# A change to a kernel

A Trainium2 kernel in raw Bass. Each change is traced through the code before it is run; then its result is given, and at the end why.

## The reference

~~~python
import numpy as np
import jax
import jax.numpy as jnp
def _softmax(x, axis=-1):
    return jax.nn.softmax(x, axis=axis)
def _gelu(x):
    return jax.nn.gelu(x, approximate=True)
def _silu(x):
    return jax.nn.silu(x)
def _sigmoid(x):
    return jax.nn.sigmoid(x)
def _layernorm(x, axis=-1, eps=1e-05):
    m = jnp.mean(x, axis=axis, keepdims=True)
    v = jnp.var(x, axis=axis, keepdims=True)
    return (x - m) / jnp.sqrt(v + eps)
def _scatter_add(tgt, idx, src, axis=0):
    return tgt.at[idx].add(src)
def _segment_sum(src, seg, n):
    return jax.ops.segment_sum(src, seg, n)
kernel_name = 'mk_adaln_d1_jaxref_r4_b2f533'
def setup_inputs(seed: int=0):
    np.random.seed(seed)
    _w = jnp.asarray
    def _L0_attn_setup():
        import jax, jax.numpy as jnp
        import numpy as np
        D_MODEL = 256
        NUM_HEADS = 16
        D_K = D_MODEL // NUM_HEADS
        THETA = 10000.0
        NEG_INF = -1000000000.0
        def _rope(x, positions):
            half = D_K // 2
            inv_freq = 1.0 / THETA ** (jnp.arange(0, D_K, 2, dtype=jnp.float32) / D_K)
            angles = positions.astype(jnp.float32)[:, None] * inv_freq
            cos, sin = (jnp.cos(angles), jnp.sin(angles))
            xe = x[..., 0::2]
            xo = x[..., 1::2]
            re = xe * cos - xo * sin
            ro = xe * sin + xo * cos
            return jnp.stack([re, ro], axis=-1).reshape(x.shape).astype(x.dtype)
        key = jax.random.key(seed)
        ks = jax.random.split(key, 5)
        sigma = np.sqrt(2.0 / (D_MODEL + D_MODEL))
        x = jax.random.normal(ks[0], (2, 512, D_MODEL), dtype=jnp.float32)
        mk = lambda k: (sigma * jax.random.normal(k, (D_MODEL, D_MODEL))).astype(jnp.float32)
        return {'x': x, 'Wq': mk(ks[1]), 'bq': jnp.zeros((D_MODEL,), jnp.float32), 'Wk': mk(ks[2]), 'bk': jnp.zeros((D_MODEL,), jnp.float32), 'Wv': mk(ks[3]), 'bv': jnp.zeros((D_MODEL,), jnp.float32), 'Wo': mk(ks[4]), 'bo': jnp.zeros((D_MODEL,), jnp.float32), 'token_positions': jnp.arange(512, dtype=jnp.int64) if jax.config.jax_enable_x64 else jnp.arange(512, dtype=jnp.int32)}
    _L0_attn_in = _L0_attn_setup()
    def _L0_ffn_setup():
        import jax, jax.numpy as jnp
        import numpy as np
        B, S, D = (4, 512, 256)
        E, F = (8, 1024)
        key = jax.random.key(seed)
        ks = jax.random.split(key, 5)
        x = jax.random.normal(ks[0], (B, S, D), dtype=jnp.float32)
        switch_w = jax.random.normal(ks[1], (D, E), dtype=jnp.float32) * D ** (-0.5)
        switch_b = jnp.zeros((E,), dtype=jnp.float32)
        w1 = jax.random.normal(ks[2], (E, D, F), dtype=jnp.float32) * D ** (-0.5)
        b1 = jnp.zeros((E, F), dtype=jnp.float32)
        w2 = jax.random.normal(ks[3], (E, F, D), dtype=jnp.float32) * F ** (-0.5)
        b2 = jnp.zeros((E, D), dtype=jnp.float32)
        return {'x': x, 'switch_w': switch_w, 'switch_b': switch_b, 'w1': w1, 'b1': b1, 'w2': w2, 'b2': b2}
    _L0_ffn_in = _L0_ffn_setup()
    _L0_c = _w((lambda *s: np.random.randn(*s).astype(np.float32) * 0.05)(8, 256))
    _L0_wmod = _w((lambda *s: np.random.randn(*s).astype(np.float32) * 0.05)(256, 6 * 256) * 256 ** (-0.5))
    _d = {'L0_attn_x': _L0_attn_in['x'], 'L0_attn_Wq': _L0_attn_in['Wq'], 'L0_attn_bq': _L0_attn_in['bq'], 'L0_attn_Wk': _L0_attn_in['Wk'], 'L0_attn_bk': _L0_attn_in['bk'], 'L0_attn_Wv': _L0_attn_in['Wv'], 'L0_attn_bv': _L0_attn_in['bv'], 'L0_attn_Wo': _L0_attn_in['Wo'], 'L0_attn_bo': _L0_attn_in['bo'], 'L0_attn_token_positions': _L0_attn_in['token_positions'], 'L0_ffn_switch_w': _L0_ffn_in['switch_w'], 'L0_ffn_switch_b': _L0_ffn_in['switch_b'], 'L0_ffn_w1': _L0_ffn_in['w1'], 'L0_ffn_b1': _L0_ffn_in['b1'], 'L0_ffn_w2': _L0_ffn_in['w2'], 'L0_ffn_b2': _L0_ffn_in['b2'], 'L0_c': _L0_c, 'L0_wmod': _L0_wmod}
    _x0 = _d['L0_attn_x']
    _d['L0_attn_x'] = jax.random.normal(jax.random.fold_in(jax.random.key(seed), 1), (8, 512, 256), dtype=_x0.dtype)
    del _x0
    return _d
def reference(L0_attn_x, L0_attn_Wq, L0_attn_bq, L0_attn_Wk, L0_attn_bk, L0_attn_Wv, L0_attn_bv, L0_attn_Wo, L0_attn_bo, L0_attn_token_positions, L0_ffn_switch_w, L0_ffn_switch_b, L0_ffn_w1, L0_ffn_b1, L0_ffn_w2, L0_ffn_b2, L0_c, L0_wmod):
    def _L0_attn_ref(x, Wq, bq, Wk, bk, Wv, bv, Wo, bo, token_positions):
        import jax, jax.numpy as jnp
        import numpy as np
        D_MODEL = 256
        NUM_HEADS = 16
        D_K = D_MODEL // NUM_HEADS
        THETA = 10000.0
        NEG_INF = -1000000000.0
        def _rope(x, positions):
            half = D_K // 2
            inv_freq = 1.0 / THETA ** (jnp.arange(0, D_K, 2, dtype=jnp.float32) / D_K)
            angles = positions.astype(jnp.float32)[:, None] * inv_freq
            cos, sin = (jnp.cos(angles), jnp.sin(angles))
            xe = x[..., 0::2]
            xo = x[..., 1::2]
            re = xe * cos - xo * sin
            ro = xe * sin + xo * cos
            return jnp.stack([re, ro], axis=-1).reshape(x.shape).astype(x.dtype)
        B, S, D = x.shape
        Q = x @ Wq.T + bq
        K = x @ Wk.T + bk
        V = x @ Wv.T + bv
        def split_heads(t):
            return t.reshape(B, S, NUM_HEADS, D_K).transpose(0, 2, 1, 3)
        Q, K, V = (split_heads(Q), split_heads(K), split_heads(V))
        pos = jnp.arange(S)
        Q = _rope(Q, pos)
        K = _rope(K, pos)
        scale = 1.0 / jnp.sqrt(jnp.float32(D_K))
        scores = jnp.einsum('bhqd,bhkd->bhqk', Q, K) * scale
        causal = jnp.tril(jnp.ones((S, S), dtype=bool))
        scores = jnp.where(causal, scores, NEG_INF)
        weights = jax.nn.softmax(scores, axis=-1)
        attn = jnp.einsum('bhqk,bhkd->bhqd', weights, V)
        concat = attn.transpose(0, 2, 1, 3).reshape(B, S, D)
        return concat @ Wo.T + bo
    def _L0_ffn_ref(x, switch_w, switch_b, w1, b1, w2, b2):
        import jax, jax.numpy as jnp
        import numpy as np
        B, S, D = (4, 512, 256)
        E, F = (8, 1024)
        b, s, d = x.shape
        t = x.reshape(-1, d)
        logits = t @ switch_w + switch_b
        route_prob = jax.nn.softmax(logits, axis=-1)
        route_prob_max = jnp.max(route_prob, axis=-1)
        routes = jnp.argmax(route_prob, axis=-1)
        out = jnp.zeros_like(t)
        n_experts = w1.shape[0]
        for e in range(n_experts):
            h = jax.nn.gelu(t @ w1[e] + b1[e])
            y = h @ w2[e] + b2[e]
            mask = (routes == e)[:, None]
            out = jnp.where(mask, y, out)
        out = out * route_prob_max[:, None]
        return out.reshape(b, s, d)
    x = L0_attn_x
    mod = (_silu(L0_c) @ L0_wmod).reshape(L0_c.shape[0], 6, 1, -1)
    sa, ca, ga, sb, cb, gb = (mod[:, 0], mod[:, 1], mod[:, 2], mod[:, 3], mod[:, 4], mod[:, 5])
    ga = (2 * (ga >= 0) - 1) * jnp.maximum(jnp.abs(ga), 0.25)
    gb = (2 * (gb >= 0) - 1) * jnp.maximum(jnp.abs(gb), 0.25)
    h = _layernorm(x, axis=-1) * (1 + ca) + sa
    x = x + ga * _L0_attn_ref(h, L0_attn_Wq, L0_attn_bq, L0_attn_Wk, L0_attn_bk, L0_attn_Wv, L0_attn_bv, L0_attn_Wo, L0_attn_bo, L0_attn_token_positions)
    h = _layernorm(x, axis=-1) * (1 + cb) + sb
    x = x + gb * _L0_ffn_ref(h, L0_ffn_switch_w, L0_ffn_switch_b, L0_ffn_w1, L0_ffn_b1, L0_ffn_w2, L0_ffn_b2)
    return x
_drawn_inputs = setup_inputs
def setup_inputs(seed=0):
    import zlib
    import numpy as np
    out = dict(_drawn_inputs(seed))
    spreads = {'L0_attn_bq': (0.0, 0.8),
     'L0_attn_bk': (0.0, 2.0),
     'L0_attn_bv': (0.0, 0.314),
     'L0_attn_bo': (0.0, 0.313),
     'L0_ffn_switch_b': (0.0, 0.426),
     'L0_ffn_b1': (0.0, 0.8),
     'L0_ffn_b2': (0.0, 0.8)}
    factors = {}
    for name, (base, spread) in spreads.items():
        noise = np.random.default_rng([zlib.crc32(name.encode()), seed]).standard_normal(out[name].shape)
        drawn = base * np.exp(spread * noise) if base else spread * noise
        out[name] = jnp.asarray(drawn.astype(out[name].dtype))
    for name, factor in factors.items():
        out[name] = (out[name] * factor).astype(out[name].dtype)
    return out
~~~

## The kernel

This version passes the check below. Parts that the changes do not touch are left out, as marked.

~~~python
import concourse.bass as bass
from concourse import mybir
from contextlib import ExitStack, nullcontext
from math import prod
F32 = mybir.dt.float32
F16 = mybir.dt.float16
BF16 = mybir.dt.bfloat16
I32 = mybir.dt.int32
ALU = mybir.AluOpType
ACT = mybir.ActivationFunctionType
AX = mybir.AxisListType
B, S, D = 8, 512, 256
H = 16
DK = D // H
P = 128
QT = S // P
NT = B * QT
KC = D // P
E, F = 8, 1024
NSLOT_T = NT + E
# ... lines 21 to 24 left out
HW = 64
NEG = -1.0e30
ROUND = 1.5 * 2.0 ** 23
SCALE = 1.0 / DK ** 0.5
# ... lines 29 to 34 stand in the diff
        n = min(2, S // length(blk)) if length(blk) * 2 <= S else 1
        for first in range(0, 2, n):
            for j in range(2):
                out.append((blk, first, n, j))
    return out
MAX_SHOTS = shots(lambda qt: P * (qt + 1))
EXP_SHOTS = shots(lambda kb: S - P * kb)
# ... lines 42 to 44 left out
def ge(eng, sem, count):
    if isinstance(count, int) and count <= 0:
        return
    eng.wait_ge(sem, count)
def build(nc, x, wq, bq, wk, bk, wv, bv, wo, bo, switch_w, switch_b, w1, b1, w2, b2, c, wmod,
          rope_cos, rope_sin, out):
    with ExitStack() as whole:
        sems = {}
        def sem(name):
# ... lines 54 to 61 stand in the diff
        logits = sb("logits", [P, NT, E])
        mod_t = sb("mod_t", [P, 6 * KC, B])
# ... lines 64 to 96 stand in the diff
        def bank(name):
            return ctx.enter_context(nc.psum_tensor(name, [P, 512], F32))
# ... lines 99 to 121 left out
        gated = sb("gated", [P, D])
# ... lines 123 to 144 left out
        mod_m = prob[0:B, 1, 2560:2560 + 2 * D].rearrange("p (g d) -> p g d", g=2)
        BR = 4 * D // 64
# ... lines 147 to 153 stand in the diff
        w_loaded, wo_loaded, mod_loaded, c_loaded = sem("w_loaded"), sem("wo_loaded"), sem("mod_loaded"), sem("c_loaded")
        bias_loaded, rope_loaded = sem("bias_loaded"), sem("rope_loaded")
        bias_spread = sem("bias_spread")
        masks_done = sem("masks_done")
# ... lines 158 to 163 stand in the diff
        xt_ps, ht_done, qk_ps, v_ps = sem("xt_ps"), sem("ht_done"), sem("qk_ps"), sem("v_ps")
        rope_done, rot_done, hi_done, lo_done = (sem("rope_done"), sem("rot_done"), sem("hi_done"),
                                                 sem("lo_done"))
# ... lines 167 to 199 left out
        def _(sp):
# ... lines 201 to 217 left out
            sp.dma_start(gates_dram.rearrange("g (b d) -> b g d", b=B), mod_r).then_inc(gates_saved, 16)
            sp.wait_ge(gates_saved, 16)
            sp.dma_start(gate_a[:, :, :].rearrange("p b d -> p (b d)"), gates_dram[0].partition_broadcast(P)).then_inc(gates_loaded, 16)
# ... lines 221 to 223 left out
            def swap_xr(b, half, k):
                sp.wait_ge(x1_done, QT * (b - 1))
# ... lines 226 to 231 stand in the diff
                    load_xs(2 * k + half + 1, 1 - half)
                    swap_xr(2 * k + half, half, k)
# ... lines 234 to 236 left out
            for half in range(2):
                b = B - 2 + half
                sp.wait_ge(x1_done, QT * (b + 1))
# ... lines 240 to 245 stand in the diff
            nc.gpsimd.memset(ident16[:, :], 0.0).then_inc(masks_done, 1)
            nc.gpsimd.memset(ident_b[:, :], 0.0).then_inc(masks_done, 1)
            nc.gpsimd.memset(causal[:, :, :], 0.0).then_inc(masks_done, 1)
            pool.wait_ge(masks_done, 4)
            for m in (ident, ident16, ident_b):
# ... lines 251 to 267 left out
            def rotate(T, par, t):
# ... lines 269 to 271 left out
                nc.gpsimd.tensor_tensor(rot[:, :], rot_a[:, :], rot_b[:, :], ALU.add).then_inc(rot_done, 1)
# ... lines 273 to 297 left out
        def _(pe):
            mm = nc.tensor.matmul
# ... lines 300 to 349 left out
            def q_transposes(T, par, t, ps):
                pe.wait_ge(hi_done, 2 * T + 2)
# ... lines 352 to 363 left out
            def max_scores(V, par, g, s):
                qt, first, n, j = MAX_SHOTS[s]
# ... lines 366 to 372 left out
                for m in range(n):
                    mm(ps_max[j][:, m * L:(m + 1) * L], q_t[:, par, 2 * g + first + m, qt * P:(qt + 1) * P],
                       k_t[:, par, j, 2 * g + first + m, 0:L], start=(m == 0), stop=False,
                       skip_group_check=True)
                o = ps_max[j][:, 0:n * L].rearrange("p (m l) -> p m l", m=n)[:, :, L - P:L]
                mm(o, ident_b[:, :], causal[:, 0:n, :], start=False, stop=True,
                   skip_group_check=True).then_inc(max_ps, 1)
# ... lines 380 to 388 left out
            def scores(U, par, g, s):
                kb, first, n, j = EXP_SHOTS[s]
# ... lines 391 to 395 left out
                for m in range(n):
                    last = mm(ps_sc[j][:, m * L:(m + 1) * L], k_t[:, par, j, 2 * g + first + m, kb * P:(kb + 1) * P],
                              q_t[:, par, 2 * g + first + m, kb * P:S], start=(m == 0), stop=(m == n - 1),
                              skip_group_check=True)
# ... lines 400 to 507 left out
        def _(act):
# ... lines 509 to 539 left out
            def exps(U, half, s):
                kb, first, n, j = EXP_SHOTS[s]
# ... lines 542 to 587 left out
        def _(dve):
            done = [0]
            def link(ins):
                done[0] += 1
                ins.then_inc(setup_chain, 1)
                dve.wait_ge(setup_chain, done[0])
# ... lines 594 to 604 left out
            def zeros(par):
                for j in range(2):
                    rows = slice(HW * (1 - j), HW * (2 - j))
# ... lines 608 to 642 left out
            def rope(T, t, ps=ps_b):
# ... lines 644 to 648 left out
                b2 = rot_b[:, :].rearrange("p (h d two) -> p h d two", two=2, d=DK // 2)
# ... lines 650 to 664 left out
            def keep_kt(T, par, t, ps=ps_a):
                dve.wait_ge(aug_ps, 2 * T + 2)
                nc.vector.tensor_copy(k_t[HW:P, par, 1, :, t * P:(t + 1) * P],
                                      ps[HW:P, :].bitcast(F16).rearrange("p (m q) -> p m q", q=P)).then_inc(kt2_kept, 1)
            def maxima(V, half, s):
                qt, first, n, j = MAX_SHOTS[s]
# ... lines 671 to 675 left out
            def negated(V, half, par, g):
                dve.wait_ge(max_done, NSHOT * V + NSHOT)
                q_v = q_aug[:, par, :, :].rearrange("p t (h w) -> p t h w", w=HW)
                nc.vector.tensor_scalar(q_v[:, :, HG * g:HG * (g + 1), 3 * DK], row_max[:, half, :, :],
                                        -1.0, None, ALU.mult).then_inc(negmax_done, 1)
            def divide(W, par, g):
# ... lines 682 to 685 left out
                nc.vector.tensor_tensor(att[:, par, :, HG * DK * g:HG * DK * (g + 1)].rearrange("p t (c d) -> p t c d", c=HG),
                                        sums[:, :, :, 0:DK], recip[:, :, :, None].to_broadcast([P, QT, HG, DK]),
                                        ALU.mult).then_inc(att_done, 1)
            def residual(X, b, par, t, load_count):
                if t == 0:
                    dve.wait_ge(xr_loaded[par], load_count)
                dve.wait_ge(o_ps, X + 1)
                gate = gate_a[:, b, :] if isinstance(b, int) else gate_a[:, bass.ds(b, 1), :].rearrange("p b d -> p (b d)")
                nc.vector.tensor_tensor(gated[:, :], ps_nd[:, KC * P:KC * P + D], gate, ALU.mult).then_inc(gated_done, 1)
                dve.wait_ge(gated_done, X + 1)
                nc.vector.tensor_tensor(xr[:, par, t, :], xr[:, par, t, :], gated[:, :], ALU.add).then_inc(x1_done, 1)
# ... lines 697 to 731 left out
            def unit(i, n):
# ... lines 733 to 763 left out
                if has(i, n + LEAD + 1):
                    with when(dve, i, n + LEAD + 1):
# ... lines 766 to 768 left out
                        modulate(T + 1, bass.ds(b_t, 1))
                if has_t:
                    with when(dve, i, n + LEAD):
                        keep_kt(T, *place(n + LEAD))
            all_units(dve, unit)
# ... lines 774 to 781 stand in the diff
        def bank(name):
            return ctx.enter_context(nc.psum_tensor(name, [P, 512], F32))
        x1 = sb("x1", [P, 2, QT, D])
        rows = sb("rows", [P, 2, QT, 2 * D], F16)
# ... lines 786 to 798 left out
        ps_logit, ps_rank, ps_token = bank("ps_logit"), bank("ps_rank"), bank("ps_token")
# ... lines 800 to 803 left out
        iota_i = sb("iota_i", [P, NSLOT_T])
        ecmp = sb("ecmp", [P, NSLOT_T, E])
        ahead = sb("ahead", [P, P])
        ones = sb("ones", [P, P])
        small = sb("small", [P, 512])
        top, denom, prob_max, first = (small[:, n * NT:(n + 1) * NT] for n in range(4))
        tiles_of, tiles_a, tiles_b, start_of = (small[:, 128 + n * E:128 + (n + 1) * E] for n in range(4))
# ... lines 811 to 817 stand in the diff
        in_row = h_t[:, :, :, :].rearrange("p a c s -> p (a c s)").bitcast(F16)[:, 0:NT * P].rearrange("p (t r) -> p t r", r=P)
        spare = x1[:, :, :, :].rearrange("p a t d -> p (a t d)").bitcast(F16)
        in_tile = spare[:, 0:NT * NSLOT_T].rearrange("p (t j) -> p t j", j=NSLOT_T)
# ... lines 821 to 828 stand in the diff
        rows_stored = [sem("c_rows_stored0"), sem("c_rows_stored1")]
        raw_loaded, raw_scaled, w_hi_done, w_lo_done = ([sem(f"{n}{c}") for c in range(4)] for n in
                                                        ("raw_loaded", "raw_scaled", "w_hi_done", "w_lo_done"))
        half_set, gate_done, gate_saved = sem("c_half_set"), sem("c_gate_done"), sem("c_gate_saved")
        slots_found = sem("c_slots_found")
# ... lines 834 to 839 left out
        hi_done, lo_done, logit_kept = sem("c_hi_done"), sem("c_lo_done"), sem("c_logit_kept")
# ... lines 841 to 871 left out
        def _(sp):
            for b in range(2):
                sp.dma_start(x1[:, b, :, :], x1_v[b]).then_inc(x1_loaded[b], 16)
            sp.dma_start(b2_f[:, :], b2.rearrange("e (c p) -> (e c) p", p=P)).then_inc(b2_split_in, 16)
            sp.dma_start(sw[:, :, :], switch_w.rearrange("(c p) e -> p c e", p=P)).then_inc(small_in, 16)
            sp.dma_start(sw_b[:, :], switch_b.partition_broadcast(P)).then_inc(small_in, 16)
            sp.dma_start(b1_nat[:, :], b1.rearrange("e (f p) -> (e f) p", p=P)).then_inc(small_in, 16)
# ... lines 879 to 881 left out
            for n in range(3):
                sp.dma_start(b2_parts[n:n + 1, :].rearrange("a (r p) -> a r p", p=P), b2_s[:, n, :]).then_inc(b2_spread, 16)
            def next_chunk(e, c):
                sp.wait_ge(w_lo_done[c], e + 1)
# ... lines 886 to 892 stand in the diff
                    sp.wait_ge(xh, QT * (b + 1))
                    sp.dma_start(x1[:, u, :, :], x1_v[b + 2]).then_inc(x1_loaded[u], 16)
                if not isinstance(b, int) or b:
                    store_rows(b - 1, 1 - u)
                    e, half = before(i, u)
                    for c in (2 * half, 2 * half + 1):
                        next_chunk(e, c)
            batches(sp, step)
            store_rows(B - 1, 1)
# ... lines 902 to 908 stand in the diff
                    next_chunk(e, c)
            sp.wait_ge(gate_saved, 16)
            sp.wait_ge(b2_spread, 48)
            for u in range(2):
                sp.wait_ge(rows_stored[u], 16 * (B // 2))
# ... lines 914 to 922 stand in the diff
            def low_half(e, c, scaled_before):
                pool.wait_ge(raw_scaled[c], scaled_before + 1)
                nc.gpsimd.tensor_tensor(chunk(w1_lo, w2_lo, e, c), staged(c), chunk(w1_hi, w2_hi, e, c),
                                        ALU.subtract).then_inc(w_lo_done[c], 1)
            def step(i, u):
                if not (last(i) and u):
                    rstd_of(2 * i + u + 1)
                low_half(i, 2 * u + 1, i)
# ... lines 931 to 938 left out
            nc.gpsimd.memset(ahead[:, :], 1.0).then_inc(iotas, 1)
            pool.wait_ge(iotas, 9)
            nc.gpsimd.affine_select(out=ahead[:, :], in_=ahead[:, :], compare_op=ALU.is_gt, fill=0.0, base=0,
                                    pattern=[[1, P]], channel_multiplier=-1).then_inc(iotas, 1)
            rstd_of(0)
            batches(pool, step)
            with pool.Fori(E // 2, E - 1) as e:
                for c in range(W_CHUNKS):
# ... lines 947 to 955 stand in the diff
        def _(pe):
            mm = nc.tensor.matmul
            pe.wait_ge(small_in, 48)
            nc.tensor.transpose(ps_rank[:, 0:E * F // P], b1_nat[:, :], ident[0:E * F // P, 0:E * F // P]).then_inc(b1_ps, 1)
            def normed(b):
                for t in range(QT):
                    pe.wait_ge(xh, QT * b + t + 1)
                    for k in range(KC):
                        done = nc.tensor.transpose(ps_xt[k][:, t * P:(t + 1) * P], xhat[:, t, k * P:(k + 1) * P], ident[:, :])
                done.then_inc(xt_ps, 1)
            def step(i, u):
                b = 2 * i + u
                pe.wait_ge(ht_done, KC * b + KC)
                for t in range(QT):
                    for k in range(KC):
                        at = (t % 2) * D + k * P
                        done = nc.tensor.transpose(ps_row[t // 2][:, at:at + P], h_t[:, u, k, t * P:(t + 1) * P], ident[:, :])
                    if t % 2:
                        done.then_inc(row_ps, 1)
                if not (last(i) and u):
                    normed(b + 1)
                ge(pe, logit_kept, b)
                for t in range(QT):
                    for k in range(KC):
                        done = mm(ps_logit[:, t * E:(t + 1) * E], h_t[:, u, k, t * P:(t + 1) * P], sw[:, k, :],
                                  start=(t == 0 and k == 0), stop=(k == KC - 1), skip_group_check=True)
                done.then_inc(logit_ps, 1)
# ... lines 983 to 989 left out
            mm(ps_rank[:, NT * E:2 * NT * E], ones[:, :], flat, start=False, stop=True, skip_group_check=True).then_inc(rank_ps, 1)
# ... lines 991 to 996 left out
        def _(act):
            act.wait_ge(b1_ps, 1)
            nc.scalar.activation(b1_t[:, :, :].rearrange("p e f -> p (e f)"), ps_rank[:, 0:E * F // P], ACT.Copy).then_inc(b1_kept, 1)
            def high_half(e, c, scale_raw):
                act.wait_ge(raw_loaded[c], 16 * e + 16)
                nc.scalar.activation(chunk(w1_hi, w2_hi, e, c), staged(c), ACT.Copy, scale=W_SCALE).then_inc(w_hi_done[c], 1)
# ... lines 1003 to 1005 left out
            def step(i, u):
                b = 2 * i + u
                ge(act, rows_stored[u], 16 * i)
                for q in range(2):
                    act.wait_ge(row_ps, 2 * b + q + 1)
                    nc.scalar.activation(rows[:, u, 2 * q:2 * q + 2, 0:D], ps_row[q][:, :].rearrange("p (t d) -> p t d", t=2),
                                         ACT.Copy).then_inc(hi_done, 1)
                for c in (2 * u, 2 * u + 1):
                    high_half(i, c, c % 2 == 1)
                act.wait_ge(logit_ps, b + 1)
                nc.scalar.activation(logits[:, bass.ds(QT * b, QT), :].rearrange("p t e -> p (t e)"), ps_logit[:, 0:QT * E],
                                     ACT.Copy).then_inc(logit_kept, 1)
# ... lines 1018 to 1026 left out
        def _(dve):
            def statistics(b, par, load_count):
                dve.wait_ge(x1_loaded[par], load_count)
# ... lines 1030 to 1037 left out
                nc.vector.tensor_scalar(var_eps[:, :], mean_var[:, :, 1], LN_EPS, None, ALU.add).then_inc(var, 1)
            def low_rows(b, par):
                for q in range(2):
                    dve.wait_ge(hi_done, 2 * b + q + 1)
                    pair = rows[:, par, 2 * q:2 * q + 2, :]
                    nc.vector.tensor_tensor(pair[:, :, D:2 * D], ps_row[q][:, :].rearrange("p (t d) -> p t d", t=2),
                                            pair[:, :, 0:D], ALU.subtract).then_inc(lo_done, 1)
# ... lines 1045 to 1049 left out
            def step(i, u):
                b = 2 * i + u
                dve.wait_ge(rs, b + 1)
                for t in range(QT):
                    nc.vector.tensor_scalar(xhat[:, t, :], x1[:, u, t, :], mean_var[:, t, 0:1], rstd[:, t:t + 1],
                                            ALU.subtract, ALU.mult).then_inc(xh, 1)
                if not (last(i) and u):
                    statistics(b + 1, 1 - u, 16 * (i + (u + 1) // 2 + 1))
                if not isinstance(b, int) or b:
                    e, half = before(i, u)
                    low_half(e, 2 * half)
                    low_rows(b - 1, 1 - u)
                dve.wait_ge(xt_ps, b + 1)
                for k in range(KC):
                    nc.vector.tensor_scalar(h_t[:, u, k, :], ps_xt[k][:, :],
                                            mod_t[:, 4 * KC + k, bass.ds(b, 1)], mod_t[:, 3 * KC + k, bass.ds(b, 1)],
                                            ALU.mult, ALU.add).then_inc(ht_done, 1)
# ... lines 1067 to 1081 left out
            def link(ins):
                done[0] += 1
                ins.then_inc(chain, 1)
                dve.wait_ge(chain, done[0])
            tt, ts, red = nc.vector.tensor_tensor, nc.vector.tensor_scalar, nc.vector.tensor_reduce
# ... lines 1087 to 1092 left out
            tt(shifted, logits[:, :, :], top_b, ALU.subtract).then_inc(shifted_done, 1)
# ... lines 1094 to 1096 left out
            ins = tt(onehot, iota_e, first[:, :, None].to_broadcast([P, NT, E]), ALU.is_equal)
            ins.then_inc(onehot_done, 1)
# ... lines 1099 to 1101 left out
            ts(gate_p, prob_max, 1.0 / W_SCALE, None, ALU.mult).then_inc(gate_done, 1)
# ... lines 1103 to 1107 left out
            step = 1
            while step < NT:
                nc.vector.tensor_copy(b2_[:, 0:step, :], a[:, 0:step, :]).then_inc(chain, 1)
# ... lines 1111 to 1118 left out
            step = 1
            while step < E:
                nc.vector.tensor_copy(tb[:, 0:step], ta[:, 0:step]).then_inc(chain, 1)
# ... lines 1122 to 1141 left out
            link(tt(in_tile, slot_tile[:, :, None].to_broadcast([P, NT, NSLOT_T]),
                    iota_s[:, None, :].to_broadcast([P, NT, NSLOT_T]), ALU.is_equal))
            tt(parts[:, :, 0, :], in_tile, tile_no[:, :, None].to_broadcast([P, NT, NSLOT_T]), ALU.mult).then_inc(tables_done, 1)
            ts(parts[:, :, 1, :], in_tile, iota_p[:, :], None, ALU.mult).then_inc(tables_done, 1)
            dve.wait_ge(token_ps, 1)
            link(ts(empty, ps_token[:, 0:NSLOT_T], 0.0, float(2 * NT * P), ALU.is_equal, ALU.mult))
            link(nc.vector.scalar_tensor_tensor(out=token_f, in0=ps_token[:, 0:NSLOT_T], scalar=float(P), in1=empty,
# ... lines 1149 to 1167 stand in the diff
        hid_lo = sb("hid_lo", [P, 2, FC, P], F16)
        y = sb("y", [P, 2, D])
        scale3 = sb("scale3", [3, P], BF16)
# ... lines 1171 to 1323 stand in the diff
        "w2": "L0_ffn_w2", "b2": "L0_ffn_b2", "c": "L0_c", "wmod": "L0_wmod"}
def rope_tables():
    import numpy as np
    inv_freq = np.float32(1.0) / np.float32(10000.0) ** (np.arange(0, DK, 2, dtype=np.float32) / np.float32(DK))
    angles = (np.arange(S, dtype=np.float32)[:, None] * inv_freq.astype(np.float32)).astype(np.float64)
# ... lines 1329 to 1344 left out
~~~

## The check

Each version is built for the chip and then run in the instruction-level simulator with its race detector on. The run must end, and the outputs must be finite and agree with the reference within bounds. A version can fail by a data race, a semaphore race, a deadlock, NaN or inf, wrong values, a read of memory that it has not written, or a refusal by the build. The simulator fills memory that was never written with NaN and refuses most reads of bytes that still belong to an earlier tile.

## Change 1, to the kernel above

~~~diff
--- before.py
+++ after.py
@@ -29,6 +29,9 @@
 LN_EPS = 1e-5
 ADA_MIN = 0.25
 LEAD = 5
+ROW = 3 * D + 1
+AT_X1, AT_GATE, AT_P = D, 2 * D, 3 * D
+NB = 4
 def shots(length):
     out = []
     for blk in range(QT):
@@ -54,8 +57,7 @@
             if name not in sems:
                 sems[name] = whole.enter_context(nc.semaphore(name))
             return sems[name]
-        x1_dram = nc.dram_tensor("x1_dram", [B * S, D + 1], F32, kind="Internal").ap()
-        h_dram = nc.dram_tensor("h_dram", [B * S, 2 * D], F16, kind="Internal").ap()
+        row_dram = nc.dram_tensor("row_dram", [B * S, ROW], F32, kind="Internal").ap()
         gates_dram = nc.dram_tensor("gates_dram", [2, B * D], F32, kind="Internal").ap()
         def sb(name, shape, dt=F32):
             return whole.enter_context(nc.sbuf_tensor(name, shape, dt))
@@ -64,33 +66,25 @@
         ident = sb("ident", [P, P])
         ident16 = sb("ident16", [P, P], F16)
         attention_part(nc, sem, x, wq, bq, wk, bk, wv, bv, wo, bo, c, wmod, rope_cos, rope_sin,
-                       x1_dram, gates_dram, mod_t, ident, ident16)
+                       row_dram, gates_dram, mod_t, ident, ident16)
         w1_hi, w1_lo = (sb(n, [P, E, KC, F], F16) for n in ("w1_hi", "w1_lo"))
         w2_hi, w2_lo = (sb(n, [P, E, F // P, D], F16) for n in ("w2_hi", "w2_lo"))
         b1_t = sb("b1_t", [P, E, F // P])
         b2_parts = sb("b2_parts", [3, E * D], BF16)
         token = sb("token", [P, NSLOT_T], I32)
-        gate_row = sb("gate_row", [P, NSLOT_T], I32)
         tile_e = sb("tile_e", [P, NSLOT_T], I32)
-        rows = sb("slot_rows", [P, 2, 2 * D], F16)
-        slot_x1 = sb("slot_x1", [P, 2, D + 1])
-        slot_gate = sb("slot_gate", [P, 2, D])
+        slots = sb("slots", [P, NB, ROW])
         def of_slots(table, j):
             return bass.IndirectOffsetOnAxis(ap=table[:, j:j + 1], axis=0)
-        def fetch_rows(j):
-            nc.gpsimd.indirect_dma_start(rows[:, j % 2, :], None, h_dram, of_slots(token, j), bounds_check=NT * P - 1,
-                                         oob_is_err=False).then_inc(sem(f"rows_loaded{j % 2}"), 16)
-        def fetch_x1(j):
-            nc.gpsimd.indirect_dma_start(slot_x1[:, j % 2, :], None, x1_dram, of_slots(token, j), bounds_check=NT * P - 1,
-                                         oob_is_err=False).then_inc(sem(f"x1_fetched{j % 2}"), 16)
-            nc.gpsimd.indirect_dma_start(slot_gate[:, j % 2, :], None, gates_dram.rearrange("g (b d) -> (g b) d", d=D),
-                                         of_slots(gate_row, j)).then_inc(sem(f"gate_fetched{j % 2}"), 16)
-        route_part(nc, sem, x1_dram, h_dram, w1, b1, w2, b2, switch_w, switch_b, logits, mod_t, ident,
-                   w1_hi, w1_lo, w2_hi, w2_lo, b1_t, b2_parts, token, gate_row, tile_e, rows, slot_x1, fetch_rows)
+        def fetch(j):
+            nc.gpsimd.indirect_dma_start(slots[:, j % NB, :], None, row_dram, of_slots(token, j), bounds_check=NT * P - 1,
+                                         oob_is_err=False).then_inc(sem(f"slot_loaded{j % NB}"), 16)
+        route_part(nc, sem, row_dram, w1, b1, w2, b2, switch_w, switch_b, logits, mod_t, ident,
+                   w1_hi, w1_lo, w2_hi, w2_lo, b1_t, b2_parts, token, tile_e, slots, fetch)
         expert_part(nc, sem, ident16, w1_hi, w1_lo, w2_hi, w2_lo, b1_t, b2_parts, token, tile_e,
-                    rows, slot_x1, slot_gate, of_slots, fetch_rows, fetch_x1, out)
+                    slots, of_slots, fetch, out)
 def attention_part(nc, sem, x, wq, bq, wk, bk, wv, bv, wo, bo, c, wmod, rope_cos, rope_sin,
-                   x1_dram, gates_dram, mod_t, ident, ident16):
+                   row_dram, gates_dram, mod_t, ident, ident16):
     with ExitStack() as ctx:
         def sb(name, shape, dt=F32):
             return ctx.enter_context(nc.sbuf_tensor(name, shape, dt))
@@ -147,7 +141,7 @@
         bias_f, bias_rest = sb("bias_f", [BR, 64]), sb("bias_rest", [BR, 64])
         bias_parts = sb("bias_parts", [BR, 3, 64], BF16)
         x_v = x.rearrange("b (t p) d -> b p t d", p=P)
-        x1_v = x1_dram[:, 0:D].rearrange("(b t p) d -> b p t d", t=QT, p=P)
+        x1_v = row_dram[:, AT_X1:AT_X1 + D].rearrange("(b t p) d -> b p t d", t=QT, p=P)
         xs_loaded = [sem("xs_loaded0"), sem("xs_loaded1")]
         xr_loaded = [sem("xr_loaded0"), sem("xr_loaded1")]
         x1_stored = [sem("x1_stored0"), sem("x1_stored1")]
@@ -158,6 +152,7 @@
         wt_ps, wt_kept, c_exp_done, silu_done = sem("wt_ps"), sem("wt_kept"), sem("c_exp_done"), sem("silu_done")
         ct_ps, ct_kept, mod_ps, mod_kept = sem("ct_ps"), sem("ct_kept"), sem("mod_ps"), sem("mod_kept")
         gates_ps, gates_done, gates_saved = sem("gates_ps"), sem("gates_done"), sem("gates_saved")
+        gate_rows_saved = sem("gate_rows_saved")
         gates_loaded, bias_split, setup_chain = sem("gates_loaded"), sem("bias_split"), sem("setup_chain")
         stats_done, rstd_done, xhat_done = sem("stats_done"), sem("rstd_done"), sem("xhat_done")
         mv_done, var_done = sem("mv_done"), sem("var_done")
@@ -226,6 +221,8 @@
                 sp.dma_start(x1_v[b - 2], xr[:, half, :, :]).then_inc(x1_stored[half], 16)
                 sp.wait_ge(x1_stored[half], 16 * k)
                 sp.dma_start(xr[:, half, :, :], x_v[b]).then_inc(xr_loaded[half], 16)
+            sp.dma_start(row_dram[:, AT_GATE:AT_GATE + D].rearrange("(b s) d -> b s d", b=B),
+                         gates_dram[1].rearrange("(b d) -> b d", b=B)[:, None, :].to_broadcast([B, S, D])).then_inc(gate_rows_saved, 16)
             load_xs(2, 0)
             with sp.Fori(1, B // 2 - 1) as k:
                 for half in range(2):
@@ -240,6 +237,7 @@
                 sp.dma_start(x1_v[b], xr[:, half, :, :]).then_inc(x1_stored[half], 16)
             for half in range(2):
                 sp.wait_ge(x1_stored[half], 16 * (B // 2))
+            sp.wait_ge(gate_rows_saved, 16)
         @block.gpsimd
         def _(pool):
             nc.gpsimd.memset(ident[:, :], 0.0).then_inc(masks_done, 1)
@@ -774,8 +772,8 @@
             divide(NU - 1, *place(NU - 1))
             for X in range(NT - QT, NT):
                 residual(X, B - 1, *place(X), 16 * (B // 2))
-def route_part(nc, sem, x1_dram, h_dram, w1, b1, w2, b2, switch_w, switch_b, logits, mod_t, ident,
-               w1_hi, w1_lo, w2_hi, w2_lo, b1_t, b2_parts, token, gate_row, tile_e, rows_0, slot_x1, fetch_rows):
+def route_part(nc, sem, row_dram, w1, b1, w2, b2, switch_w, switch_b, logits, mod_t, ident,
+               w1_hi, w1_lo, w2_hi, w2_lo, b1_t, b2_parts, token, tile_e, slots, fetch):
     with ExitStack() as ctx:
         def sb(name, shape, dt=F32):
             return ctx.enter_context(nc.sbuf_tensor(name, shape, dt))
@@ -811,7 +809,7 @@
         slot_f = small[:, 160:160 + NT]
         expert_f = small[:, 192:192 + NSLOT_T]
         slot_row, slot_tile = small[:, 256:256 + NT], small[:, 288:288 + NT]
-        token_f, empty, batch_f = (small[:, 320 + n * NSLOT_T:320 + (n + 1) * NSLOT_T] for n in range(3))
+        token_f, empty = (small[:, 320 + n * NSLOT_T:320 + (n + 1) * NSLOT_T] for n in range(2))
         gate_p = small[:, 440:440 + NT]
         iota_r, iota_s, tile_no = sb("iota_r", [P, P]), sb("iota_s", [P, NSLOT_T]), sb("tile_no", [P, NT])
         iota_p = sb("iota_p", [P, 1])
@@ -821,8 +819,8 @@
         parts = spare[:, NT * NSLOT_T:3 * NT * NSLOT_T].rearrange("p (t a j) -> p t a j", a=2, j=NSLOT_T)
         BR = E * D // P
         b2_f, b2_rest, b2_s = sb("b2_f", [BR, P]), sb("b2_rest", [BR, P]), sb("b2_s", [BR, 3, P], BF16)
-        x1_v = x1_dram[:, 0:D].rearrange("(b t p) d -> b p t d", t=QT, p=P)
-        h_v = h_dram.rearrange("(b t p) d -> b p t d", t=QT, p=P)
+        x1_v = row_dram[:, AT_X1:AT_X1 + D].rearrange("(b t p) d -> b p t d", t=QT, p=P)
+        h_v = row_dram[:, 0:D].rearrange("(b t p) d -> b p t d", t=QT, p=P)
         w1_v = w1.rearrange("e (c p) f -> e p c f", p=P)
         w2_v = w2.rearrange("e (f p) d -> e p f d", p=P)
         x1_loaded = [sem("c_x1_loaded0"), sem("c_x1_loaded1")]
@@ -886,7 +884,7 @@
                 load_chunk(sp, e + 1, c)
             def store_rows(b, u):
                 sp.wait_ge(lo_done, 2 * b + 2)
-                sp.dma_start(h_v[b], rows[:, u, :, :]).then_inc(rows_stored[u], 16)
+                sp.dma_start(h_v[b], rows[:, u, :, :].bitcast(F32)).then_inc(rows_stored[u], 16)
             def step(i, u):
                 b = 2 * i + u
                 if not last(i):
@@ -902,7 +900,7 @@
             for c in (2, 3):
                 next_chunk(B // 2 - 1, c)
             sp.wait_ge(gate_done, 1)
-            sp.dma_start(x1_dram[:, D:D + 1].rearrange("(t p) o -> p (t o)", p=P), gate_p,
+            sp.dma_start(row_dram[:, AT_P:AT_P + 1].rearrange("(t p) o -> p (t o)", p=P), gate_p,
                          allow_slow_non_contiguous=True).then_inc(gate_saved, 16)
             with sp.Fori(E // 2, E - 1) as e:
                 for c in range(W_CHUNKS):
@@ -914,9 +912,8 @@
         @block.gpsimd
         def _(pool):
             nc.gpsimd.memset(neg_half[:, :], -0.5).then_inc(half_set, 1)
-            nc.gpsimd.memset(rows_0[:, :, :], 0.0).then_inc(half_set, 1)
-            nc.gpsimd.memset(slot_x1[:, :, :], 0.0).then_inc(half_set, 1)
-            pool.wait_ge(half_set, 3)
+            nc.gpsimd.memset(slots[:, :, :], 0.0).then_inc(half_set, 1)
+            pool.wait_ge(half_set, 2)
             def rstd_of(b):
                 pool.wait_ge(var, b + 1)
                 nc.gpsimd.tensor_tensor(rstd[:, :], var_eps[:, :], neg_half[:, :], ALU.pow).then_inc(rs, 1)
@@ -947,9 +944,10 @@
                     low_half(e, c, e if c % 2 else e - E // 2)
             for u in range(2):
                 pool.wait_ge(rows_stored[u], 16 * (B // 2))
-            pool.wait_ge(slots_found, 2)
-            for j in range(2):
-                fetch_rows(j)
+            pool.wait_ge(gate_saved, 16)
+            pool.wait_ge(slots_found, 1)
+            for j in range(NB):
+                fetch(j)
             for c in (0, 2):
                 low_half(E - 1, c, E // 2 - 1)
         @block.tensor
@@ -1149,19 +1147,17 @@
                                                 op0=ALU.mult, op1=ALU.add))
             link(tt(token_f, token_f, ps_token[:, NSLOT_T:2 * NSLOT_T], ALU.add))
             ts(token[:, :], token_f, -float(P), None, ALU.add).then_inc(slots_found, 1)
-            link(ts(batch_f, ps_token[:, 0:NSLOT_T], 1.0 / QT, -1.0 / QT - (QT - 1) / (2 * QT), ALU.mult, ALU.add))
-            link(ts(batch_f, batch_f, ROUND, None, ALU.add))
-            ts(gate_row[:, :], batch_f, float(B) - ROUND, None, ALU.add).then_inc(slots_found, 1)
             for c in (1, 3):
                 low_half(E - 1, c)
 def expert_part(nc, sem, ident16, w1_hi, w1_lo, w2_hi, w2_lo, b1_t, b2_parts, token, tile_e,
-                rows, slot_x1, slot_gate, of_slots, fetch_rows, fetch_x1, out):
+                slots, of_slots, fetch, out):
     with ExitStack() as ctx:
         def sb(name, shape, dt=F32):
             return ctx.enter_context(nc.sbuf_tensor(name, shape, dt))
         def bank(name):
             return ctx.enter_context(nc.psum_tensor(name, [P, 512], F32))
         FC = F // P
+        HF = FC // 2
         tok_t = sb("tok_t", [P, 2, 2, KC, P], F16)
         hid = sb("hid", [P, 2, FC, P])
         hid_hi = sb("hid_hi", [P, 2, FC, P], F16)
@@ -1171,153 +1167,128 @@
         ps_x = bank("ps_x")
         ps_h = [[bank(f"ps_h{a}{b}") for b in range(2)] for a in range(2)]
         ps_y = [bank("ps_y0"), bank("ps_y1")]
-        rows_loaded = [sem("rows_loaded0"), sem("rows_loaded1")]
+        slot_loaded = [sem(f"slot_loaded{n}") for n in range(NB)]
         scale_done = sem("scale_done")
         x_ps, x_kept, h_ps, gelu_done = sem("f_x_ps"), sem("f_x_kept"), sem("f_h_ps"), sem("f_gelu")
         hi_done, lo_done, y_ps, y_kept = sem("f_hi"), sem("f_lo"), sem("f_y_ps"), sem("f_y_kept")
         y_stored = [sem("y_stored0"), sem("y_stored1")]
-        x1_fetched = [sem("x1_fetched0"), sem("x1_fetched1")]
-        gate_fetched = [sem("gate_fetched0"), sem("gate_fetched1")]
         gated = sem("l_gated")
         out_rows = out.rearrange("b s d -> (b s) d")
         NJ = NSLOT_T - 1
         block = ctx.enter_context(nc.Block())
-        def steps(eng, step):
-            step(0, 0, first=True)
-            with eng.Fori(0, (NJ - 1) // 2) as i:
-                for u in range(2):
-                    step(2 * i + u + 1, (u + 1) % 2)
+        def loads_before(j):
+            return 16 * (j // NB + 1)
         @block.gpsimd
         def _(pool):
             nc.gpsimd.memset(scale3[:, :], W_SCALE).then_inc(scale_done, 1)
-            def store_y(j):
+            for j in range(NJ):
                 pool.wait_ge(y_kept, j + 1)
+                if j + NB < NJ:
+                    fetch(j + NB)
                 nc.gpsimd.indirect_dma_start(out_rows, of_slots(token, j), y[:, j % 2, :], None, bounds_check=NT * P - 1,
                                              oob_is_err=False).then_inc(y_stored[j % 2], 16)
-            for j in range(2):
-                fetch_x1(j)
-            for j in range(2, NSLOT_T):
-                pool.wait_ge(x_ps, j - 1)
-                fetch_rows(j)
-                if j >= 3:
-                    store_y(j - 3)
-                    fetch_x1(j - 1)
-            for j in range(NJ - 2, NJ):
-                store_y(j)
             pool.wait_ge(y_stored[0], 16 * ((NJ + 1) // 2))
             pool.wait_ge(y_stored[1], 16 * (NJ // 2))
         @block.tensor
         def _(pe):
             mm = nc.tensor.matmul
-            def transposes(j, half, load_count):
-                pe.wait_ge(rows_loaded[half], load_count)
+            def expert_of(j):
+                return pe.value_load(tile_e[0:1, j:j + 1], min_val=0, max_val=E - 1)
+            def transposes(j):
+                pe.wait_ge(slot_loaded[j % NB], loads_before(j))
                 ge(pe, x_kept, j)
                 for n in range(2 * KC):
                     last = nc.tensor.transpose(ps_x[:, :].bitcast(F16)[:, n * P:(n + 1) * P],
-                                               rows[:, half, n * P:(n + 1) * P], ident16[:, :])
+                                               slots[:, j % NB, 0:D].bitcast(F16)[:, n * P:(n + 1) * P], ident16[:, :])
                 last.then_inc(x_ps, 1)
-            def product1(j, half, e, q):
+            def product1(j, e, q):
                 if q == 0:
                     pe.wait_ge(x_kept, j + 1)
-                for q in (q,):
-                    for f in range(q * FC // 2, (q + 1) * FC // 2):
-                        o = ps_h[half][q][:, (f % (FC // 2)) * P:(f % (FC // 2) + 1) * P]
-                        n = 0
-                        for k in range(KC):
-                            for w, parts in ((w1_hi, (0, 1)), (w1_lo, (0,))):
-                                for part in parts:
-                                    last = mm(o, w[:, bass.ds(e, 1), k, f * P:(f + 1) * P].rearrange("p e f -> p (e f)"), tok_t[:, half, part, k, :],
-                                              start=(n == 0 and f % (FC // 2) == 0), stop=(n == 3 * KC - 1),
-                                              skip_group_check=True)
-                                    n += 1
-                    last.then_inc(h_ps, 1)
-            def product2(j, half, e):
-                pe.wait_ge(hi_done, 2 * j + 2)
-                pe.wait_ge(lo_done, 2 * j + 2)
-                mm(ps_y[half][:, 0:D], scale3[:, :], b2_parts[:, bass.ds(e * D, D)], start=True, stop=False)
+                ge(pe, gelu_done, 2 * (j - 2) + q + 1)
+                for f in range(q * HF, (q + 1) * HF):
+                    o = ps_h[j % 2][q][:, (f % HF) * P:(f % HF + 1) * P]
+                    n = 0
+                    for k in range(KC):
+                        for w, parts in ((w1_hi, (0, 1)), (w1_lo, (0,))):
+                            for part in parts:
+                                last = mm(o, w[:, bass.ds(e, 1), k, f * P:(f + 1) * P].rearrange("p e f -> p (e f)"),
+                                          tok_t[:, j % 2, part, k, :], start=(n == 0 and f % HF == 0),
+                                          stop=(n == 3 * KC - 1), skip_group_check=True)
+                                n += 1
+                last.then_inc(h_ps, 1)
+            def product2(j, e):
+                ge(pe, y_kept, j - 1)
                 for f in range(FC):
+                    if f % HF == 0:
+                        pe.wait_ge(hi_done, 2 * j + f // HF + 1)
+                        pe.wait_ge(lo_done, 2 * j + f // HF + 1)
+                    if f == 0:
+                        mm(ps_y[j % 2][:, 0:D], scale3[:, :], b2_parts[:, bass.ds(e * D, D)], start=True, stop=False)
                     for a, w in ((hid_hi, w2_hi), (hid_lo, w2_hi), (hid_hi, w2_lo)):
-                        last = mm(ps_y[half][:, 0:D], a[:, half, f, :], w[:, bass.ds(e, 1), f, :].rearrange("p e d -> p (e d)"),
+                        last = mm(ps_y[j % 2][:, 0:D], a[:, j % 2, f, :], w[:, bass.ds(e, 1), f, :].rearrange("p e d -> p (e d)"),
                                   start=False, stop=(f == FC - 1 and w is w2_lo))
                 last.then_inc(y_ps, 1)
             pe.wait_ge(scale_done, 1)
-            transposes(0, 0, 16)
-            e0 = pe.value_load(tile_e[0:1, 0:1], min_val=0, max_val=E - 1)
-            product1(0, 0, e0, 0)
-            transposes(1, 1, 16)
-            product1(0, 0, e0, 1)
-            def steps_of(i, count):
-                _, e = nc.values_load_multi_w_load_instructions(tile_e[0:1, bass.ds(UNROLL * i, count + 1)],
-                                                                engines=[mybir.EngineType.PE], min_val=0, max_val=E - 1)
-                for u in range(count):
-                    j, half = UNROLL * i + u + 1, (u + 1) % 2
-                    product1(j, half, e[u + 1], 0)
-                    transposes(j + 1, 1 - half, 16 * (UNROLL // 2 * i + (u + 2) // 2 + 1))
-                    product1(j, half, e[u + 1], 1)
-                    product2(j - 1, 1 - half, e[u])
-            UNROLL = 8
-            with pe.Fori(0, (NJ - 1) // UNROLL) as i:
-                steps_of(i, UNROLL)
-            if (NJ - 1) % UNROLL:
-                steps_of((NJ - 1) // UNROLL, (NJ - 1) % UNROLL)
-            e = pe.value_load(tile_e[0:1, NJ - 1:NJ], min_val=0, max_val=E - 1)
-            product2(NJ - 1, 0, e)
+            transposes(0)
+            e = expert_of(0)
+            product1(0, e, 0)
+            transposes(1)
+            product1(0, e, 1)
+            for j in range(1, NJ):
+                ahead = expert_of(j)
+                product1(j, ahead, 0)
+                if j + 1 < NJ:
+                    transposes(j + 1)
+                product1(j, ahead, 1)
+                product2(j - 1, e)
+                e = ahead
+            product2(NJ - 1, e)
         @block.scalar
         def _(act):
-            def keep_x(j, half):
+            def keep_x(j):
                 act.wait_ge(x_ps, j + 1)
-                nc.scalar.activation(tok_t[:, half, :, :, :].rearrange("p a k m -> p (a k m)"),
+                nc.scalar.activation(tok_t[:, j % 2, :, :, :].rearrange("p a k m -> p (a k m)"),
                                      ps_x[:, :].bitcast(F16)[:, 0:2 * KC * P], ACT.Copy).then_inc(x_kept, 1)
-            def gelu(j, half, e):
+            def gelu(j, e):
                 for f in range(FC):
-                    q = f // (FC // 2)
-                    if f % (FC // 2) == 0:
+                    q = f // HF
+                    if f % HF == 0:
                         act.wait_ge(h_ps, 2 * j + q + 1)
-                    ins = nc.scalar.activation(hid[:, half, f, :], ps_h[half][q][:, (f % (FC // 2)) * P:(f % (FC // 2) + 1) * P],
+                        ge(act, lo_done, 2 * (j - 2) + q + 1)
+                    ins = nc.scalar.activation(hid[:, j % 2, f, :], ps_h[j % 2][q][:, (f % HF) * P:(f % HF + 1) * P],
                                                ACT.Gelu_apprx_tanh, bias=b1_t[:, bass.ds(e, 1), f], scale=1.0 / W_SCALE)
-                    if f % (FC // 2) == FC // 2 - 1:
+                    if f % HF == HF - 1:
                         ins.then_inc(gelu_done, 1)
-            keep_x(0, 0)
-            e0 = act.value_load(tile_e[0:1, 0:1], min_val=0, max_val=E - 1)
-            keep_x(1, 1)
-            gelu(0, 0, e0)
-            with act.Fori(0, (NJ - 1) // 2) as i:
-                for u in range(2):
-                    j = 2 * i + u + 1
-                    e = act.value_load(tile_e[0:1, bass.ds(j, 1)], min_val=0, max_val=E - 1)
-                    keep_x(j + 1, u)
-                    gelu(j, (u + 1) % 2, e)
+            keep_x(0)
+            for j in range(NJ):
+                e = act.value_load(tile_e[0:1, j:j + 1], min_val=0, max_val=E - 1)
+                if j + 1 < NJ:
+                    keep_x(j + 1)
+                gelu(j, e)
         @block.vector
         def _(dve):
-            def halves(j, half):
+            def halves(j):
                 for q in range(2):
                     dve.wait_ge(gelu_done, 2 * j + q + 1)
-                    sl = slice(q * FC // 2, (q + 1) * FC // 2)
-                    nc.vector.tensor_copy(hid_hi[:, half, sl, :], hid[:, half, sl, :]).then_inc(hi_done, 1)
+                    ge(dve, y_ps, j - 1)
+                    sl = slice(q * HF, (q + 1) * HF)
+                    nc.vector.tensor_copy(hid_hi[:, j % 2, sl, :], hid[:, j % 2, sl, :]).then_inc(hi_done, 1)
                     dve.wait_ge(hi_done, 2 * j + q + 1)
-                    nc.vector.tensor_tensor(hid_lo[:, half, sl, :], hid[:, half, sl, :], hid_hi[:, half, sl, :],
+                    nc.vector.tensor_tensor(hid_lo[:, j % 2, sl, :], hid[:, j % 2, sl, :], hid_hi[:, j % 2, sl, :],
                                             ALU.subtract).then_inc(lo_done, 1)
-            def keep_y(j, half, fetched):
+            def keep_y(j):
                 dve.wait_ge(y_ps, j + 1)
-                dve.wait_ge(x1_fetched[half], fetched)
-                dve.wait_ge(gate_fetched[half], fetched)
-                nc.vector.scalar_tensor_tensor(out=y[:, half, :], in0=ps_y[half][:, 0:D], scalar=slot_x1[:, half, D:D + 1],
-                                               in1=slot_gate[:, half, :], op0=ALU.mult, op1=ALU.mult).then_inc(gated, 1)
+                ge(dve, y_stored[j % 2], 16 * (j // 2))
+                nc.vector.scalar_tensor_tensor(out=y[:, j % 2, :], in0=ps_y[j % 2][:, 0:D], scalar=slots[:, j % NB, AT_P:AT_P + 1],
+                                               in1=slots[:, j % NB, AT_GATE:AT_GATE + D], op0=ALU.mult, op1=ALU.mult).then_inc(gated, 1)
                 dve.wait_ge(gated, j + 1)
-                nc.vector.tensor_tensor(y[:, half, :], y[:, half, :], slot_x1[:, half, 0:D], ALU.add).then_inc(y_kept, 1)
-            halves(0, 0)
-            halves(1, 1)
-            keep_y(0, 0, 16)
-            halves(2, 0)
-            keep_y(1, 1, 16)
-            with dve.Fori(1, (NJ - 1) // 2) as i:
-                for u in range(2):
-                    j = 2 * i + u + 1
-                    halves(j, (u + 1) % 2)
-                    dve.wait_ge(y_stored[u], 16 * i)
-                    keep_y(j - 1, u, 16 * i + 16)
-            dve.wait_ge(y_stored[0], 16 * ((NJ - 1) // 2))
-            keep_y(NJ - 1, 0, 16 * ((NJ + 1) // 2))
+                nc.vector.tensor_tensor(y[:, j % 2, :], y[:, j % 2, :], slots[:, j % NB, AT_X1:AT_X1 + D],
+                                        ALU.add).then_inc(y_kept, 1)
+            for j in range(NJ):
+                halves(j)
+                if j:
+                    keep_y(j - 1)
+            keep_y(NJ - 1)
 _INS = {"x": "L0_attn_x", "wq": "L0_attn_Wq", "bq": "L0_attn_bq", "wk": "L0_attn_Wk", "bk": "L0_attn_bk",
         "wv": "L0_attn_Wv", "bv": "L0_attn_bv", "wo": "L0_attn_Wo", "bo": "L0_attn_bo",
         "switch_w": "L0_ffn_switch_w", "switch_b": "L0_ffn_switch_b", "w1": "L0_ffn_w1", "b1": "L0_ffn_b1",
~~~

### Trace

1. Hunks in order.
- Constants: `ROW` = 769, `AT_X1` = 256, `AT_GATE` = 512, `AT_P` = 768, `NB` = 4.
- DRAM: `x1_dram` and `h_dram` become `row_dram` [4096, 769] F32.
- SBUF: `gate_row`, `slot_rows`, `slot_x1`, `slot_gate` become `slots` [P, 4, 769]. `fetch` replaces three fetches, with semaphores `slot_loaded0..3`.
- Attention: `x1_v` takes columns 256:512. A new DRAM-to-DRAM gate broadcast increments `gate_rows_saved`.
- Route: `h_v` takes columns 0:256 through a bitcast, and `gate_p` goes to column 768. There is one memset of `slots`, `half_set` is awaited at 2 and `slots_found` at 1, and pool waits `gate_saved`.
- Experts: all loops become Python loops over 39 slots, with new `ge` waits on `gelu_done`, `lo_done`, `y_kept` and `y_ps`.

2. Row layout. `rows[:, u, :, :]` is [P, 4, 512] F16, and the bitcast gives [P, 4, 256] F32, the shape of `h_v[b]`. On reading, `slots[:, j % NB, 0:D].bitcast(F16)` is [P, 512], cut in four 128-wide pieces for n = 0..3. A 3076-byte slot pitch keeps 2-byte and 4-byte alignment. Could a pair of F16 values look like an F32 NaN? That needs a high half of 0x7F80 or above, which is already an F16 NaN. Finite halves therefore stay finite words.

3. Gate broadcast. The source is `gates_dram[1]`, viewed as [8, 256] and repeated over 512 rows. It stands on the SP queue after `sp.wait_ge(gates_saved, 16)`, so the source has landed. The slowest dimension is 8, hence 8 engines with 512 runs each, well below 65,535. Row b*512+s gets gate b, which is what `gate_row` computed before. The closing `sp.wait_ge(gate_rows_saved, 16)` finishes it before the attention block ends.

4. Does that write meet the `x1_v` stores in flight? Columns 512:768 against 256:512 are disjoint bytes. In the route part, `h_v` writes columns 0:256 while `x1_v` reads 256:512, and `gate_p` writes column 768. These too are disjoint, so only a detector working on bounding ranges would object, and nothing printed suggests one.

5. First fetches. Pool waits `rows_stored[u]` at 64, `gate_saved` at 16 and `slots_found` at 1. The x1 and gate columns were complete at the end of attention, so all 769 columns are written. `slots_found` now has exactly one printed increment, at `token`. `gate_saved` comes from SP after `gate_done`, ahead of its `Fori`, and `gate_done` does not need the later pool work. No cycle forms there.

6. Initial content. `memset(slots)` is the second `half_set` increment and pool waits 2 before going on. Empty slots have tokens beyond `bounds_check`, so those partitions keep zeros or the row from an earlier slot of that buffer, both finite. Their output store is skipped by the same bound.

7. Space. Persistent bytes per partition: weights 131072, `slots` 12304, `b2_parts` 4096, and logits, mod, identities, `b1_t` and tables about 2750, in all about 150200. The route part adds `x1`, `rows` and `h_t` at 8192 each and many hidden tiles. Growth is 12304 − 6312 = 5992 bytes. The total cannot be formed because lines 786 to 803 are left out. A rough count with staging stays under 208 KiB, but this remains a risk.

8. Ring reuse. Pool at j = 0 waits `y_kept` 1, then fetches slot 4 into buffer 0. Readers of buffer 0 are `transposes(0)` and `keep_y(0)`. `keep_y(0)` is finished by `y_kept` 1. It waited for `y_ps` 1, raised by a matmul issued after the transposes, and the Trainium skill's TensorE page says matmuls complete in program order. At j = 17 buffer 1 takes slot 21, and `transposes(21)` waits 16*(5+1) = 96, the sixth load of that buffer. At j = 34 the last fetch is 38, and `loads_before(38)` = 160 on buffer 2, its tenth load. Each semaphore has one load in flight.

9. DVE reads `slots` with no wait of its own. PE waited for the load before `transposes(j)`, and `y_ps` j+1 carries that order to `keep_y(j)`. It is closed by transitivity.

10. Output ring. `keep_y(2)` waits `y_stored[0]` ≥ 16, meaning store 0. `keep_y(38)` waits 16*19, meaning stores 0..36. The final waits are 16*20 and 16*19 for 20 even and 19 odd stores. In `keep_y`, the `gated` wait separates the two instructions on `y`, which the DVE page demands.

11. PSUM and product buffers. `product1(2, e, 0)` waits `gelu_done` 1, the read of `ps_h[0][0]` by slot 0; with q = 1 it waits 2. For j < 2 the counts are ≤ 0 and `ge` skips them. `product2(j)` waits `y_kept` j−1, covering `keep_y(j-2)` on that bank. `transposes(j)` waits `x_kept` j. `keep_x(j)` overwrites `tok_t[j % 2]` after `x_ps` j+1, which follows both halves of `product1(j-2)`. Seven banks are in use.

12. Hidden activations. `gelu(j)` waits `lo_done` 2(j−2)+q+1, so `hid` was read by both DVE operations. `halves(j)` waits `y_ps` j−1, so `product2(j-2)` has read `hid_hi` and `hid_lo`. In `product2` the bias matmul starts the bank at f = 0; the second-half waits at f = 4 come before their reads.

13. Can the order deadlock? Trip j = 1: `product1(1,0)` needs `x_kept` 2 from `keep_x(1)`, placed before `gelu(0)`. `transposes(2)` then lets `keep_x(2)` run, and `gelu(1)` needs only `h_ps`. `product2(0)` needs `halves(0)`. Trip j = 20: `transposes(21)` needs fetch 21, which needs `keep_y(17)` and `product2(17)`, issued in trip 18. `product2(19)` needs `y_kept` 18 from `keep_y(17)`, while DVE may sit in `halves(20)`, whose `gelu(20)` input was issued earlier by PE. Last trip: j = 38 skips transposes and `keep_x` alike, then `product2(38)` and `keep_y(38)` close. No cycle.

14. Registers. PE and ACT now each issue 39 `value_load` calls in straight code, where the loops held about nine and three. At most two expert values are live on PE. Whether the builder frees dead ones is not shown, and the Trainium skill does not say. It stands as an open build risk. The values are loaded in time: `e = ahead` hands slot j−1's expert to `product2` correctly.

15. Operands. `scalar_tensor_tensor` reads one PSUM input, an F32 [P,1] pointer and an SBUF tensor, all from partition 0; GpSimd touches only SBUF and DRAM. Both are legal.

16. Weighing. No printed line gives a race, hang or wrong value. The riskiest new access is `fetch(j + NB)` overwriting a slot buffer, closed by `pool.wait_ge(y_kept, j + 1)`. What remains is builder risk, from space and from registers. The forecast is a pass.

Verdict before the run: it passes the check (chance of passing: 74 in 100).

### Result

The version passed the check. It also gave the right result on a Trainium2 chip.

## Why change 1 passed

A near version produced NaN or inf:

~~~text
NonfiniteError: row_dram has 384 nan elements, 0.38860103626943004% of the runs that the gather moves
~~~

From that version to this one:

~~~diff
--- before.py
+++ after.py
@@ -30,5 +30,5 @@
 ADA_MIN = 0.25
 LEAD = 5
-ROW = 3 * D + 4
+ROW = 3 * D + 1
 AT_X1, AT_GATE, AT_P = D, 2 * D, 3 * D
 NB = 4
~~~

Each gather copies whole rows: `fetch` reads `row_dram` through `of_slots(token, j)`, all `ROW` columns at once. Every column therefore needs a writer before the first `fetch`. With `ROW = 3 * D + 1`, that is 769, the writers leave no hole. `h_v` stores columns 0 to 255, `x1_v` 256 to 511, the `AT_GATE` broadcast 512 to 767, and the `gate_p` store column 768. SP ends attention after the `x1_stored` waits and `sp.wait_ge(gate_rows_saved, 16)`. Pool waits for `rows_stored` and `gate_saved` before it calls `fetch(j)`.

The near version differs only in `ROW = 3 * D + 4`, or 772. Columns 769, 770 and 771 then have no writer. One gather of 128 rows moves 128 × 772 = 98,816 elements, of which 128 × 3 = 384 were never written. That is 0.3886 percent, the message's own figures, so the cause is pinned.

The deciding rule comes from the check as stated, that memory never written holds NaN, and from the message, which counts NaN in the runs the gather moves. No printed expert read touches those three columns; the last one used is `AT_P`. The near version's NaN would therefore likely not reach `out`; no chip run of it is shown. The passing version was right on the chip.

The trace in hindsight. Step 5 decided it with "all 769 columns are written": 256 + 256 + 256 + 1 = 769, and the waits before `fetch` cover the stores. Step 16 ranked ring reuse as the riskiest access instead; that wait is sound, but the near version broke on row coverage.

One false detail, in step 14: "the loops held about nine and three". The PE loop loaded nine values, but the ACT loop held two `value_load` calls; the third stood before it.

The result settles the open build doubts, space in step 7 and registers in step 14, and step 4's doubt about bounding ranges. Step 7 rested on left-out allocations. Step 5's claim that `gate_done` needs no later pool work rested partly on left-out vector lines; the run ended, so no deadlock arose there.

To carry over. When separate DRAM tensors are packed into one row that a gather moves whole, add up the columns each store writes and compare the sum with the row width, padding included, since padding with no writer is moved too.
